# A change to a kernel

A Trainium2 kernel in raw Bass. Each change is traced through the code before it is run; then its result is given, and at the end why.

## The inputs

The reference program's inputs, by name, type and shape:

~~~text
x: float32 [2, 1024, 256]
ctx_1024: float32 [2, 77, 256]
L0_xattn_w_q: float32 [256, 256]
L0_xattn_w_k: float32 [256, 256]
L0_xattn_w_v: float32 [256, 256]
L0_xattn_w_o: float32 [256, 256]
L0_ffn_gate_w: float32 [8, 256]
L0_ffn_w1: float32 [8, 256, 256]
L0_ffn_w2: float32 [8, 256, 256]
L0_ffn_w3: float32 [8, 256, 256]
L0_ffn_sw1: float32 [256, 256]
L0_ffn_sw2: float32 [256, 256]
L0_ffn_sw3: float32 [256, 256]
L0_ffn_expert_bias: float32 [8]
~~~

## The kernel

This version passes the check below. Parts that the changes do not touch are left out, as marked.

~~~python
import numpy as np
import concourse.bass as bass
from concourse import mybir
F32 = mybir.dt.float32
F32R = mybir.dt.float32r
BF16 = mybir.dt.bfloat16
I32 = mybir.dt.int32
U32 = mybir.dt.uint32
ALU = mybir.AluOpType
ACT = mybir.ActivationFunctionType
AXX = mybir.AxisListType.X
P = 128
BATCH, SEQ, DIM = 2, 1024, 256
KEYS, HEADS = 77, 16
HD = DIM // HEADS
TOKENS = BATCH * SEQ
TILES = TOKENS // P
TILES_PER_BATCH = SEQ // P
KT = DIM // P
EXPERTS, TOPK = 8, 2
EPS = 1e-5
BANK = 512
HEADS_PER_BANK = 4
BANK_COLS = HEADS_PER_BANK * KEYS
HALF_COLS = HEADS * KEYS // 2
CHUNKS = -(-HEADS * KEYS // P)
WHOLE_CHUNKS, CHUNK_REST = divmod(HEADS * KEYS, P)
PCOLS = CHUNKS * P
VHEADS = 3
VN = CHUNKS * VHEADS
# ... lines 31 to 38 stand in the diff
EXPERT, SCORE, ID_EVEN, ID_ODD = DIM, DIM + 2, DIM + 4, DIM + 5
ROW = DIM + 6
ROW_BUFS = 8
LIST_BUFS = 4
RESULTS = TOPK * TOKENS
TILES_B = TOPK * TOKENS // P + EXPERTS - 1
PART = 512
PARTS = (EXPERTS + 1) * EW // PART
PART_ORDER = tuple(range(EXPERTS * EW // PART, PARTS)) + tuple(range(EXPERTS * EW // PART))
SHARED_PARTS = EW // PART
# ... lines 49 to 62 stand in the diff
    for g, (first, n) in enumerate(GROUPS):
        if first + n - 1 == t:
            return g
    return None
def placed_in(i):
    for g, (first, n) in enumerate(GROUPS):
# ... lines 69 to 71 left out
def group_of(t):
    return max(g for g, (first, _) in enumerate(GROUPS) if first <= t)
def shared_tile(n):
# ... lines 75 to 89 stand in the diff
    return t.rearrange("p (a b) -> p a b", a=a)
def layer_kernel(nc, x, xt, ctxt, wqt, wkt, wvt, wot, gatet, bias, wffn, out):
# ... lines 92 to 110 left out
    wq, attn, attn_t = attn_both[:, :], attn_both[:, 0:DIM], attn_both[:, DIM:2 * DIM]
    gate = sb("gate", KT * EXPERTS)
    bias_b = sb("bias_b", EXPERTS)
    w_stage = sb("w_stage", STAGES * PART)
    w_hi = sb("w_hi", (EXPERTS + 1) * EW, F32R)
    w_lo = sb("w_lo", (EXPERTS + 1) * EW, F32R)
    k_hi = sb("k_hi", BATCH * 2 * BANK_COLS, F32R)
    k_lo = sb("k_lo", BATCH * 2 * BANK_COLS, F32R)
    vals = sb("vals", BATCH * VN * HV)
    ident = sb("ident", P)
    mean_of = sb("mean_of", P)
# ... lines 122 to 125 left out
    silu_table = sb("silu_table", 1)
# ... lines 127 to 142 left out
    probs, probs_t = sb("probs", PCOLS), sb("probs_t", PCOLS)
# ... lines 144 to 148 left out
    mask_sum = sb("mask_sum", (len(GROUPS) + 1) * EXPERTS, BF16)
    dest = sb("dest", TILES * TOPK, I32)
    counts, counts_i = sb("counts", EXPERTS), sb("counts_i", EXPERTS, I32)
    over = sb("over", EXPERTS * TILES)
    n_tiles, end_tile = sb("n_tiles", EXPERTS), sb("end_tile", EXPERTS)
# ... lines 154 to 159 stand in the diff
    v_rows = v_rows0[:, :], act_s[:, 0:CHUNKS * HD]
    is_mine, shares = sb("is_mine", TOPK), sb("shares", TOPK)
    share, place = sb("share", TILES_B), sb("place", TILES_B, I32)
    list_rows = probs[:, 0:LIST_BUFS * ROW]
    y_rows = probs_t[:, 0:2 * DIM]
    passed = probs_t[:, 2 * DIM:2 * DIM + TILES_B * EXPERTS]
    passed_n = probs_t[:, 2 * DIM + TILES_B * EXPERTS:2 * DIM + 2 * TILES_B * EXPERTS]
    sum_tiles = w_hi[:, 0:TILES * TOPK * DIM].bitcast(F32).rearrange("p (t w) -> p t w", t=TILES)
# ... lines 168 to 174 stand in the diff
        "x0_in x1_in x2_in x3_in xt0_in xt1_in xt2_in xt3_in ctx_in wk_in wq_in wv_in wo_in gate_in bias_in "
        "w_in0 w_in1 w_in2 w_in3 split_hi split_lo "
        "filled masked pads_done k_ps k_high k_low k_masked head_rows v_ps v_out v_stored v_in0 v_in1 v_done "
        "mean_ps centred "
        "ln1_step rstd1_done q_ps q_high q_low s_ps maxed peak_ps peak_out shifted exped pt_ps pt_out "
# ... lines 180 to 188 stand in the diff
    links_of = [2 + 2 * n + 6 for _, n in GROUPS]
    links_before = [sum(links_of[:g]) for g in range(len(GROUPS))]
    with nc.Block() as block:
        @block.sync
        def _(sp):
# ... lines 194 to 202 left out
            sp.wait_ge(s["filled"], 17)
            for b in range(BATCH):
                to = v3(v_rows[b], CHUNKS)
# ... lines 206 to 212 left out
            for n, part in enumerate(PART_ORDER):
# ... lines 214 to 217 left out
                sp.dma_start(w_stage[:, cols(n % STAGES, PART)],
                             wffn[:, cols(part, PART)]).then_inc(w_in[n % STAGES], 16)
# ... lines 220 to 222 left out
            for e in range(EXPERTS):
                n_rows = sp.value_load(counts_i[0:1, e:e + 1], min_val=0, max_val=TOKENS)
                sp.dma_start(lists[bass.ds(n_rows + e * REGION, P), :], pad_rows[:, :]).then_inc(s["pad_out"], 16)
# ... lines 226 to 244 left out
                sp.dma_start(out_tiles[:, t:t + tiles, :], resid_tiles[:, t:t + tiles, :]).then_inc(s["c_out"], 16)
            sp.wait_ge(s["c_out"], 16 * len(SUM_GROUPS))
        @block.gpsimd
        def _(pool):
# ... lines 249 to 267 left out
            pool.tensor_tensor(head_mask[:, :], head_of[:, 0:HEADS_PER_BANK], head_of[:, HEADS_PER_BANK:],
                               ALU.add).then_inc(s["masked"], 1)
# ... lines 270 to 287 left out
            def norm_scale(t):
                pool.wait_ge(s["ln2_step"], 4 * (t + 1))
                pool.tensor_tensor(rstd2[:, t:t + 1], ve2[:, t:t + 1], minus_half[:, :],
                                   ALU.pow).then_inc(s["rstd2_done"], 1)
                pool.wait_ge(s["rstd2_done"], 2 * t + 1)
                pool.tensor_tensor(shift2[:, t:t + 1], minus_mean[:, t:t + 1], rstd2[:, t:t + 1],
                                   ALU.mult).then_inc(s["rstd2_done"], 1)
            def scatter(t):
                slot = t % ROW_BUFS
                pool.wait_ge(s["dest_done"], group_of(t) + 1)
                for k in range(TOPK):
                    n = t * TOPK + k
# ... lines 300 to 327 stand in the diff
            for j in range(TILES_B):
                par = j % 2
                pool.wait_ge(s["b_y"], j + 1)
# ... lines 331 to 336 stand in the diff
            act.dma_start(wq[:, :], wqt).then_inc(s["wq_in"], 16)
            act.dma_start(wv, wvt).then_inc(s["wv_in"], 16)
            act.dma_start(gate[:, :], gatet).then_inc(s["gate_in"], 16)
            act.dma_start(bias_b[:, :], bias.partition_broadcast(P)).then_inc(s["bias_in"], 16)
            def copied(to, source, ready, value, done):
                act.wait_ge(s[ready], value)
                act.activation(to, source, ACT.Copy).then_inc(s[done], 1)
# ... lines 344 to 348 left out
            def exponentials(i, g):
# ... lines 350 to 352 left out
                act.activation(v3(probs[:, cols(g, HALF_COLS)], 2),
                               v3(psum[:, 2 * g * BANK:2 * (g + 1) * BANK], 2)[:, :, 0:BANK_COLS],
# ... lines 355 to 361 stand in the diff
                    act.activation(w_hi[:, cols(PART_ORDER[n], PART)], w_stage[:, cols(n % STAGES, PART)],
                                   ACT.Copy).then_inc(s["split_hi"], 1)
            def tokens_t(t):
                copied(x2_t[:, cols(t)], r_b[:, 0:DIM], "t2_ps", t + 1, "t2_out")
            def logits(t):
                g = group_ending(t)
                if g is not None:
                    act.wait_ge(s["gate_ps"], t + 1)
                    n = GROUPS[g][1] * EXPERTS
                    act.activation(th[:, 0:n], r_b[:, LOGIT_COL:LOGIT_COL + n], ACT.Tanh,
                                   scale=0.5).then_inc(s["tanh_g"], 1)
            def normed_rows(t):
                slot = t % ROW_BUFS
                act.wait_ge(s["rstd2_done"], 2 * t + 2)
# ... lines 376 to 390 stand in the diff
                gates = hidden_b[n % 2][:, 0:DIM]
                if shared_tile(n) is not None:
                    act.activation(act_s[:, :], gates, ACT.Silu).then_inc(s["b_silu"], 1)
                else:
                    j = n - EARLY
                    act.wait_ge(s["b_meta"], j + 1)
# ... lines 397 to 406 stand in the diff
                    need(act, b_out[j % 2], (j - j % 2) * 8)
                    act.activation(y_rows[:, cols(j % 2)], y_b[:, 0:DIM], ACT.Copy,
                                   scale=share[:, j:j + 1]).then_inc(s["b_y"], 1)
            copied(q_hi[:, :], q_b[:, 0:DIM], "q_ps", 1, "q_high")
            copied(v_raw, o_b[0:KEYS, 0:BATCH * DIM], "v_ps", 1, "v_out")
            act.wait_ge(s["v_out"], 1)
# ... lines 413 to 451 stand in the diff
        @block.vector
        def _(dve):
            tt, stt, ts = dve.tensor_tensor, dve.scalar_tensor_tensor, dve.tensor_scalar
            def values(b):
                dve.wait_ge(s[f"v_in{b}"], 32)
                to = v3(vals[:, cols(b, VN * HV)], VN)
                source = v3(v_rows[b], CHUNKS)
# ... lines 459 to 461 left out
                dve.tensor_copy(to[:, :, HD:HV], val_mask[:, :].unsqueeze(2)).then_inc(s["v_done"], 1)
# ... lines 463 to 478 left out
            def stats_variance(t):
                dve.wait_ge(s["ln1_step"], 3 * t + 2)
                ts(ve1[:, t:t + 1], mv1[:, 2 * t + 1:2 * t + 2], EPS, None, ALU.add).then_inc(s["ln1_step"], 1)
            def residual(t):
                x1 = resid[:, cols(t)]
                dve.wait_ge(s["o_ps"], t + 1)
                tt(x1, x1, a_b[:, 0:DIM], ALU.add).then_inc(s["x1_done"], 1)
# ... lines 486 to 494 left out
            def divided(t):
                heads = v3(o_b[:, 0:HEADS * HV], HEADS)
                dve.wait_ge(s["pv_ps"], t + 1)
                dve.reciprocal(row_inv[:, :].unsqueeze(2), heads[:, :, HD:HV]).then_inc(s["inv_done"], 1)
                dve.wait_ge(s["inv_done"], t + 1)
                tt(v3(attn[:, :], HEADS), heads[:, :, 0:HD],
                   row_inv[:, :].unsqueeze(2).to_broadcast([P, HEADS, HD]), ALU.mult).then_inc(s["normed"], 1)
# ... lines 502 to 504 left out
            def route_choice(g):
                n, done, w = GROUPS[g][1], links_before[g], GROUPS[g][1] * EXPERTS
                step = s["route_step"]
                dve.wait_ge(s["tanh_g"], g + 1)
                if g == 0:
                    dve.wait_ge(s["bias_in"], 16)
                ts(score[:, 0:w], th[:, 0:w], 0.5, 0.5, ALU.mult, ALU.add).then_inc(step, 1)
                dve.wait_ge(step, done + 1)
                tt(v3(ranked[:, 0:w], n), v3(score[:, 0:w], n),
                   bias_b[:, :].unsqueeze(1).to_broadcast([P, n, EXPERTS]), ALU.add).then_inc(step, 1)
                dve.wait_ge(step, done + 2)
                for u in range(n):
                    dve.max(top8[:, cols(u, EXPERTS)], ranked[:, cols(u, EXPERTS)]).then_inc(step, 1)
                for u in range(n):
                    dve.wait_ge(step, done + 3 + u)
                    dve.max_index(top8_i[:, cols(u, EXPERTS)], top8[:, cols(u, EXPERTS)],
                                  ranked[:, cols(u, EXPERTS)]).then_inc(step, 1)
            def route_masks(g):
                first, n = GROUPS[g]
                slot, done, w = first % ROW_BUFS, links_before[g] + 2 + 2 * n, n * EXPERTS
# ... lines 525 to 535 left out
                dve.wait_ge(step, done + 2)
# ... lines 537 to 539 left out
                tt(v3(mask[:, first * EXPERTS:first * EXPERTS + w], n), hot[:, :, 0, :], hot[:, :, 1, :],
                   ALU.add).then_inc(step, 1)
                dve.wait_ge(step, done + 4)
                dve.tensor_reduce(meta[:, :, SCORE:SCORE + TOPK],
                                  picked[:, 0:2 * w].rearrange("p (t k e) -> p t k e", t=n, k=TOPK),
                                  axis=AXX, op=ALU.add).then_inc(step, 1)
                with nc.allow_low_precision(reason="counts of at most sixteen are exact in bf16"):
                    dve.tensor_reduce(mask_sum[:, cols(g + 1, EXPERTS)],
                                      mask[:, 0:first * EXPERTS + w].rearrange("p (t e) -> p e t", e=EXPERTS),
                                      axis=AXX, op=ALU.add).then_inc(step, 1)
            def ranks_picked(g):
                first, n = GROUPS[g]
                w = n * EXPERTS
                hot = onehot[:, 0:2 * w].rearrange("p (t k e) -> p t k e", t=n, k=TOPK)
                to = picked_r[:, 0:2 * w].rearrange("p (t k e) -> p t k e", t=n, k=TOPK)
                dve.wait_ge(s["rank_ps"], g + 1)
                tt(to, hot, v3(a_b[:, RANK_COL:RANK_COL + w], n).unsqueeze(2)
                   .to_broadcast([P, n, TOPK, EXPERTS]), ALU.mult).then_inc(s["rank_read"], 1)
            def placed(g):
                first, n = GROUPS[g]
                slot, w = first % ROW_BUFS, n * EXPERTS
                meta = rows[:, slot * ROW:(slot + n) * ROW].rearrange("p (t c) -> p t c", t=n)
                to = picked_r[:, 0:2 * w].rearrange("p (t k e) -> p t k e", t=n, k=TOPK)
                dve.tensor_copy(meta[:, :, EXPERT:EXPERT + TOPK], v3(chosen[:, 0:n * TOPK], n)).then_inc(s["place_step"], 1)
                dve.wait_ge(s["rank_read"], g + 1)
                dve.tensor_reduce(v3(ranks2[:, 0:n * TOPK], n), to, axis=AXX, op=ALU.add).then_inc(s["place_step"], 1)
                dve.tensor_copy(meta[:, :, ID_EVEN:ID_ODD + 1],
                                ids[:, first:first + n].unsqueeze(2).to_broadcast([P, n, 2])).then_inc(s["place_step"], 1)
                dve.wait_ge(s["place_step"], 4 * g + 3)
                stt(dest_f[:, 0:n * TOPK], chosen[:, 0:n * TOPK], float(REGION), ranks2[:, 0:n * TOPK],
                    ALU.mult, ALU.add).then_inc(s["place_step"], 1)
# ... lines 571 to 576 stand in the diff
            dve.wait_ge(s["head_rows"], 1)
            ts(v3(of_head[:, :], HEADS_PER_BANK), head_row[:, :].unsqueeze(2)
               .to_broadcast([P, HEADS_PER_BANK, KEYS]), -1.0, None, ALU.mult).then_inc(s["head_rows"], 1)
            dve.wait_ge(s["k_high"], 1)
            stt(k_raw_lo, r_b[:, 0:2 * BATCH * KEYS], float(HD) ** -0.5, k_raw_hi.bitcast(F32),
                ALU.mult, ALU.subtract).then_inc(s["k_low"], 1)
            dve.wait_ge(s["mean_ps"], 1)
            tt(v3(wq_c[:, :], KT), v3(wq[:, :], KT), a_b[:, 0:DIM].unsqueeze(1).to_broadcast([P, KT, DIM]),
               ALU.subtract).then_inc(s["centred"], 1)
# ... lines 586 to 592 left out
            for i in range(TILES):
# ... lines 594 to 597 left out
                dve.wait_ge(s["s_ps"], i + 1)
                if i == 0:
                    dve.wait_ge(s["filled"], 17)
# ... lines 601 to 618 left out
                if placing is not None:
                    placed(placing)
                g = group_ending(i - 4)
                if g is not None and GROUPS[g][1] == 4:
                    route_masks(g)
                g = group_ending(i - 3)
                if g is not None:
# ... lines 626 to 637 stand in the diff
                dve.wait_ge(s["b_silu"], n + 1)
                need(dve, s["b_ht_ps"], n - 1)
                to, up = hid[:, cols(par)], hidden_b[par][:, DIM:2 * DIM]
                if shared_tile(n) is not None:
                    tt(to, act_s[:, :], up, ALU.mult).then_inc(s["b_hid"], 1)
                else:
                    j = n - EARLY
                    stt(to, up, share[:, j:j + 1], act_s[:, :], ALU.mult, ALU.mult).then_inc(s["b_hid"], 1)
            def h_low(n):
                dve.wait_ge(s["b_h_high"], n + 1)
                tt(h_lo[:, :], ht_b[:, 0:DIM], h_hi[:, :].bitcast(F32), ALU.subtract).then_inc(s["b_h_low"], 1)
            def shared_added(n):
                dve.wait_ge(s["b_y_ps"], n + 1)
                acc = resid[:, cols(shared_tile(n))]
                tt(acc, acc, y_b[:, 0:DIM], ALU.add).then_inc(s["b_added"], 1)
# ... lines 653 to 658 left out
            def my_share(j):
# ... lines 660 to 664 left out
                tt(place[:, j:j + 1], list_rows[:, a:a + 1], is_mine[:, 1:2], ALU.add).then_inc(s["b_share"], 1)
                dve.wait_ge(s["b_share"], 2 * (j + 1))
                tt(share[:, j:j + 1], shares[:, 0:1], shares[:, 1:2], ALU.add).then_inc(s["b_meta"], 1)
            def step_b(n):
                h_low(n)
                m = n + 3
# ... lines 671 to 711 stand in the diff
            dve.tensor_copy(counts_i[:, :], r_b[:, COUNT_COL:COUNT_COL + EXPERTS]).then_inc(s["counted"], 1)
            dve.tensor_copy(counts[:, :], r_b[:, COUNT_COL:COUNT_COL + EXPERTS]).then_inc(table, 1)
            ranks_picked(last)
            placed(last)
# ... lines 716 to 720 left out
            dve.tensor_reduce(n_tiles[:, :], v3(over[:, :], EXPERTS), axis=AXX, op=ALU.add).then_inc(table, 1)
            dve.wait_ge(table, 3)
            dve.tensor_tensor_scan(end_tile[:, :], ones_e[:, :], n_tiles[:, :], 0.0,
                                   ALU.mult, ALU.add).then_inc(table, 1)
            dve.wait_ge(table, 4)
            tt(v3(passed, TILES_B), iota_j[:, :].unsqueeze(2).to_broadcast([P, TILES_B, EXPERTS]),
               end_tile[:, :].unsqueeze(1).to_broadcast([P, TILES_B, EXPERTS]), ALU.is_ge).then_inc(table, 1)
            step_b(4)
            dve.wait_ge(table, 5)
            dve.tensor_reduce(expert_f[:, :], v3(passed, TILES_B), axis=AXX, op=ALU.add).then_inc(table, 1)
            tt(v3(passed_n, TILES_B), v3(passed, TILES_B),
               n_tiles[:, :].unsqueeze(1).to_broadcast([P, TILES_B, EXPERTS]), ALU.mult).then_inc(table, 1)
            dve.wait_ge(table, 7)
            dve.tensor_reduce(before_f[:, :], v3(passed_n, TILES_B), axis=AXX, op=ALU.add).then_inc(table, 1)
            dve.wait_ge(table, 8)
            tt(row_f[:, :], iota_j[:, :], before_f[:, :], ALU.subtract).then_inc(table, 1)
# ... lines 737 to 739 left out
            stt(row_f[:, :], row_f[:, :], float(P), before_f[:, :], ALU.mult, ALU.add).then_inc(table, 1)
            dve.wait_ge(table, 11)
            ts(row_i[:, :], row_f[:, :], float(EXPERTS * REGION), None, ALU.min).then_inc(table, 1)
            ts(column_i[:, :], expert_f[:, :], float(EXPERTS - 1), float(EW), ALU.min, ALU.mult).then_inc(table, 1)
# ... lines 744 to 759 stand in the diff
            mm = pe.matmul
            def product(to, stationary, moving, start=True, stop=True, group=True):
                (ah, al), (bh, bl) = stationary, moving
                mm(to, ah, bl, start=start, stop=False, skip_group_check=not group)
                mm(to, al, bh, start=False, stop=False, skip_group_check=not group)
                return mm(to, ah, bh, start=False, stop=stop and group, skip_group_check=not group)
            def transposed(to, source):
                for kt in range(KT):
                    last = pe.transpose(to[:, cols(kt, P)], source[:, cols(kt, P)], ident[:, :])
                return last
            def values():
                pe.wait_ge(s["wv_in"], 16)
                for b in range(BATCH):
                    for kt in range(KT):
                        last = mm(o_b[0:KEYS, cols(b)], ctx_t[:, cols(kt * BATCH + b, KEYS)], wv[:, cols(kt)],
                                  start=kt == 0, stop=kt == KT - 1)
                last.then_inc(s["v_ps"], 1)
            def queries(t):
# ... lines 778 to 781 left out
                for half in range(2):
                    for kt in range(KT):
                        last = mm(q_b[:, cols(half, P)], wq_c[:, kt * DIM + half * P:kt * DIM + (half + 1) * P],
                                  x_t[:, t * DIM + kt * P:t * DIM + (kt + 1) * P], start=kt == 0, stop=kt == KT - 1)
                last.then_inc(s["q_ps"], 1)
# ... lines 787 to 796 stand in the diff
                        k = [v[band, cols(batch * 2 + half, BANK_COLS)] for v in (k_hi, k_lo)]
                        last = product(bank[2 * r + half][:, 0:BANK_COLS], q, k, group=False)
                last.then_inc(s["s_ps"], 1)
            def peaks(t):
                pe.wait_ge(s["maxed"], t + 1)
                pe.transpose(a_b[:, PEAK_COL:PEAK_COL + P], row_max[:, :], ident[:, :]).then_inc(s["peak_ps"], 1)
            def shifted(t):
# ... lines 804 to 806 left out
                for g in range(4):
                    tile = slice(32 * g, 32 * (g + 1))
                    last = mm(bank[g][:, 0:BANK_COLS], peak_t[tile, :], of_head[tile, :], start=False, stop=True,
                              skip_group_check=True)
# ... lines 811 to 817 stand in the diff
                batch = t // TILES_PER_BATCH
                if t % TILES_PER_BATCH == 0:
                    pe.wait_ge(s["v_done"], (VHEADS + 1) * (batch + 1))
                for c in range(lo, hi):
                    if c % 4 == 0:
                        pe.wait_ge(s["pt_out"], 3 * t + c // 4 + 1)
                    last = mm(o_b[:, head_base(c) * HV:(head_base(c) + VHEADS) * HV],
                              probs_t[:, cols(c, P)], vals[:, cols(batch * CHUNKS + c, VHEADS * HV)],
                              start=c == 0, stop=c == CHUNKS - 1, skip_group_check=True)
                if hi == CHUNKS:
                    last.then_inc(s["pv_ps"], 1)
            def attn_transposed(t):
                pe.wait_ge(s["normed"], t + 1)
                need(pe, s["x1_done"], t)
                transposed(a_b, attn).then_inc(s["at_ps"], 1)
            def projected(t):
                if t == 0:
                    pe.wait_ge(s["wo_in"], 16)
                pe.wait_ge(s["at_out"], t + 1)
                for kt in range(KT):
                    last = mm(a_b[:, 0:DIM], attn_t[:, cols(kt, P)], wo[:, cols(kt)],
                              start=kt == 0, stop=kt == KT - 1)
                last.then_inc(s["o_ps"], 1)
            def normed_transposed(t):
                pe.wait_ge(s["xn2_done"], t + 1)
                g = group_of(t)
                if GROUPS[g][0] == t:
                    need(pe, s["tanh_g"], g)
                slot = t % ROW_BUFS
                transposed(r_b, rows[:, slot * ROW:slot * ROW + DIM]).then_inc(s["t2_ps"], 1)
            def gates(t):
                if t == 0:
                    pe.wait_ge(s["gate_in"], 16)
                pe.wait_ge(s["t2_out"], t + 1)
                a = LOGIT_COL + (t - GROUPS[group_of(t)][0]) * EXPERTS
                for kt in range(KT):
                    last = mm(r_b[:, a:a + EXPERTS], x2_t[:, t * DIM + kt * P:t * DIM + (kt + 1) * P],
                              gate[:, cols(kt, EXPERTS)], start=kt == 0, stop=kt == KT - 1)
                last.then_inc(s["gate_ps"], 1)
            def ranks(g):
                first, n = GROUPS[g]
                pe.wait_ge(s["x1_done"], PROJECTED[g])
                need(pe, s["peak_out"], min(first + n + (5 if n == 4 else 4), TILES))
                w = n * EXPERTS
                pe.wait_ge(s["route_step"], links_before[g] + links_of[g])
                mm(a_b[:, RANK_COL:RANK_COL + w], upper[:, :], mask[:, first * EXPERTS:first * EXPERTS + w],
                   start=True, stop=False)
                if g:
                    mm(v3(a_b[:, RANK_COL:RANK_COL + w], n), ones[:, :],
                       mask_sum[:, cols(g, EXPERTS)].unsqueeze(1).to_broadcast([P, n, EXPERTS]),
                       start=False, stop=False)
                for u in range(n - 1):
                    left = n - 1 - u
                    last = mm(v3(a_b[:, RANK_COL + (u + 1) * EXPERTS:RANK_COL + w], left), ones[:, :],
                              mask[:, cols(first + u, EXPERTS)].unsqueeze(1).to_broadcast([P, left, EXPERTS]),
                              start=False, stop=u == n - 2)
                last.then_inc(s["rank_ps"], 1)
# ... lines 875 to 880 stand in the diff
                for kt in range(KT):
                    last = mm(r_b[:, cols(half, BATCH * KEYS)],
                              wk[:, kt * DIM + half * P:kt * DIM + (half + 1) * P],
# ... lines 884 to 890 stand in the diff
            pe.wait_ge(s["centred"], 1)
            queries(0)
            values()
            for i in range(TILES):
# ... lines 895 to 900 stand in the diff
                peaks(i)
                if live(i - 1):
                    attended(i - 1, VALUE_SPLIT, CHUNKS)
                shifted(i)
                g = placed_in(i)
                if g is not None:
# ... lines 907 to 926 stand in the diff
                if shared_tile(n) is not None:
                    return EXPERTS * EW
# ... lines 929 to 938 stand in the diff
            ahead = [EXPERTS * EW]
            def hidden_transposed(n):
                pe.wait_ge(s["b_hid"], n + 1)
                transposed(ht_b, hid[:, cols(n % 2)]).then_inc(s["b_ht_ps"], 1)
            def down(n, column):
                pe.wait_ge(s["b_h_low"], n + 1)
                for kt in range(KT):
                    last = product(y_b[:, 0:DIM], [v[:, cols(kt, P)] for v in (h_hi, h_lo)],
                                   [v[:, bass.ds(column + KT * UP + kt * DIM, DIM)] for v in (w_hi, w_lo)],
                                   start=kt == 0, stop=kt == KT - 1)
                last.then_inc(s["b_y_ps"], 1)
            def step_b(n):
                hidden_transposed(n)
                if n + 3 < ITEMS and shared_tile(n + 3) is None:
                    if n + 3 == EARLY:
                        pe.wait_ge(s["split_lo"], PARTS * (PART // PIECE))
                        pe.wait_ge(s["table_step"], TABLE_LINKS)
                    rows_transposed(n + 3 - EARLY)
                if n + 2 < ITEMS:
                    gate_up(n + 2, ahead[0])
                column = first_column(n)
                if n + 3 < ITEMS:
                    ahead[0] = first_column(n + 3)
# ... lines 962 to 983 stand in the diff
            counted()
            down(2, shared)
            for n in range(3, ITEMS):
# ... lines 987 to 991 left out
def kernel(**inputs):
# ... lines 993 to 1002 left out
    shared = expert(a["ffn_sw1"], a["ffn_sw3"], a["ffn_sw2"])
# ... lines 1004 to 1022 left out
~~~

## The check

Each version is built for the chip and then run in the instruction-level simulator with its race detector on. The run must end, and the outputs must be finite and agree with the reference within bounds. A version can fail by a data race, a semaphore race, a deadlock, NaN or inf, wrong values, a read of memory that it has not written, or a refusal by the build. The simulator fills memory that was never written with NaN and refuses most reads of bytes that still belong to an earlier tile.

## Change 1, to the kernel above

~~~diff
--- before.py
+++ after.py
@@ -31,8 +31,11 @@
 VW = VHEADS * HD
 HV = HD + 1
 VALUE_SPLIT = 8
-SPLIT_FROM, SPLIT_PARTS = 2, 3
-SCATTERS = {9: (0,), 10: (1,), 11: (2, 3), 13: (4, 5), 14: (6, 7, 8), 15: (9,)}
+SPLIT_FROM, SPLIT_PARTS = 2, (3, 3, 3, 3, 3, 3, 3, 2, 2, 2)
+SCATTERS = {9: (0,), 10: (1,), 11: (2,), 12: (3,), 13: (4, 5), 14: (6, 7), 15: (8, 9)}
+SHARED_SPLIT = {13: (0, 1), 15: (2, 3)}
+SPLIT_BESIDE = {2: 6, 3: 7, 4: 8, 13: 9, 17: 10, 21: 11, 25: 12, 48: 13, 49: 14, 50: 15}
+HOME = (2, 3, 0, 1, 4, 5, 2, 3, 4, 5, 2, 3, 4, 5, 2, 3)
 UP = 2 * DIM
 EW = KT * UP + KT * DIM
 REGION = TOKENS + P
@@ -49,14 +52,17 @@
 STAGES = 4
 PIECE = 256
 GROUPS = ((0, 4), (4, 4), (8, 2), (10, 2), (12, 2), (14, 2))
-PROJECTED = (7, 11, 12, 14, 15, 16)
+PROJECTED = (7, 11, 12, 14, 16, 16)
 EARLY = 9
 ITEMS = TILES + TILES_B
 LAST_EXPERT = EARLY + TILES_B - 1
+POOL_SUMS = 4
 SUM_GROUPS = ((0, 2), (2, 2), (4, 2), (6, 2), (8, 1), (9, 2), (11, 2), (13, 2), (15, 1))
 LOGIT_COL, COUNT_COL = DIM, DIM + 32
 RANK_COL, PEAK_COL = DIM, DIM + P
 TABLE_LINKS = 13
+WARM_UP = 7
+TURNED_BANK = (0, 2, 3)
 def head_base(c):
     return min(P * c // KEYS, HEADS - VHEADS)
 def group_ending(t):
@@ -75,15 +81,20 @@
     if n < EARLY:
         return n
     return n - TILES_B if n > LAST_EXPERT else None
-def shared_before(n):
-    return min(n, EARLY) + max(n - LAST_EXPERT - 1, 0)
+def item_of(t):
+    return t if t < EARLY else t + TILES_B
+def split_beside(n):
+    return SPLIT_BESIDE.get(n)
 def need(eng, semaphore, value):
     if value > 0:
         eng.wait_ge(semaphore, value)
 def live(t):
     return 0 <= t < TILES
 def parts_at(i):
-    return [n for n in range(PARTS) if n // SPLIT_PARTS + SPLIT_FROM == i]
+    if not 0 <= i - SPLIT_FROM < len(SPLIT_PARTS):
+        return []
+    done = sum(SPLIT_PARTS[:i - SPLIT_FROM])
+    return list(range(done, done + SPLIT_PARTS[i - SPLIT_FROM]))
 def cols(n, width=DIM):
     return bass.ds(n * width, width)
 def v3(t, a):
@@ -154,6 +165,10 @@
     expert_f, before_f, row_f = (sb(n, TILES_B) for n in ("expert_f", "before_f", "row_f"))
     column_i, row_i = sb("column_i", TILES_B, I32), sb("row_i", TILES_B, I32)
     x2_hi, x2_lo = sb("x2_hi", 2 * DIM, F32R), sb("x2_lo", 2 * DIM, F32R)
+    homes = [[v[:, a:a + DIM] for v in pair] for pair, a in (
+        ((x2_hi, x2_lo), 0), ((x2_hi, x2_lo), DIM), ((k_hi, k_lo), 0), ((k_hi, k_lo), DIM),
+        ((k_hi, k_lo), 2 * BANK_COLS), ((k_hi, k_lo), 2 * BANK_COLS + DIM))]
+    shared_hi, shared_lo = ([homes[home][half] for home in HOME] for half in range(2))
     act_s, hid = sb("act_s", DIM), sb("hid", 2 * DIM)
     h_hi, h_lo = sb("h_hi", DIM, F32R), sb("h_lo", DIM, F32R)
     v_raw = hid[0:KEYS, 0:BATCH * DIM]
@@ -168,7 +183,7 @@
     psum = nc.alloc_psum_tensor("psum", [P, 8 * BANK], F32)
     bank = [psum[:, n * BANK:(n + 1) * BANK] for n in range(8)]
     o_b, q_b, a_b, r_b = bank[4:8]
-    hidden_b, ht_b, y_b = (bank[3], bank[0]), bank[1], bank[2]
+    hidden_b, ht_b, y_b = (bank[1], bank[0]), bank[3], bank[2]
     score_view = (psum[:, 0:4 * BANK].rearrange("p (g c) -> p g c", g=4)[:, :, 0:BANK_COLS]
                   .rearrange("p g (h k) -> p g h k", k=KEYS))
     s = {name: nc.alloc_semaphore(name) for name in (
@@ -180,9 +195,9 @@
         "pv_ps inv_done normed at_ps at_out o_ps x1_done ln2_step rstd2_done xn2_done "
         "t2_ps t2_out gate_ps tanh_g route_step rank_ps rank_read place_step dest_done "
         "scat0 scat1 scat2 scat3 scat4 scat5 scat6 scat7 counts_ps counted table_step pad_out "
-        "b_in0 b_in1 b_in2 b_in3 b_t_ps b_x_high b_x_low b_h_ps b_silu b_hid b_ht_ps b_h_high b_h_low b_y_ps "
+        "x2_high x2_low b_in0 b_in1 b_in2 b_in3 b_t_ps b_x_high b_x_low b_h_ps b_silu b_hid b_ht_ps b_h_high b_h_low b_y_ps "
         "b_added b_y b_mine b_share b_meta b_out0 b_out1 "
-        "c_in0 c_in1 c_in2 c_in3 c_in4 c_in5 c_in6 c_in7 c_in8 c_first c_sum c_out").split()}
+        "c_in0 c_in1 c_in2 c_in3 c_in4 c_in5 c_in6 c_in7 c_in8 c_pool c_first c_sum c_out").split()}
     w_in, scat = [s[f"w_in{n}"] for n in range(STAGES)], [s[f"scat{n}"] for n in range(ROW_BUFS)]
     b_in, b_out = [s[f"b_in{n}"] for n in range(LIST_BUFS)], [s["b_out0"], s["b_out1"]]
     c_in = [s[f"c_in{n}"] for n in range(len(SUM_GROUPS))]
@@ -300,28 +315,31 @@
                     pool.indirect_dma_start(
                         lists, bass.IndirectOffsetOnAxis(ap=dest[:, n:n + 1], axis=0),
                         rows[:, cols(slot, ROW)], None).then_inc(scat[slot], 16)
-            def low_parts(i):
-                for n in parts_at(i):
-                    pool.wait_ge(s["split_hi"], n + 1)
-                    for piece in range(PART // PIECE):
-                        to = bass.ds(PART_ORDER[n] * PART + piece * PIECE, PIECE)
-                        of = bass.ds((n % STAGES) * PART + piece * PIECE, PIECE)
-                        pool.tensor_tensor(w_lo[:, to], w_stage[:, of], w_hi[:, to].bitcast(F32),
-                                           ALU.subtract).then_inc(s["split_lo"], 1)
+            def low_part(n):
+                pool.wait_ge(s["split_hi"], n + 1)
+                for piece in range(PART // PIECE):
+                    to = bass.ds(PART_ORDER[n] * PART + piece * PIECE, PIECE)
+                    of = bass.ds((n % STAGES) * PART + piece * PIECE, PIECE)
+                    pool.tensor_tensor(w_lo[:, to], w_stage[:, of], w_hi[:, to].bitcast(F32),
+                                       ALU.subtract).then_inc(s["split_lo"], 1)
             query_scale(0)
             for i in range(TILES):
                 if live(i - 2):
                     norm_scale(i - 2)
+                parts = parts_at(i)
+                for n in parts[:2]:
+                    low_part(n)
                 if live(i + 1):
                     query_scale(i + 1)
+                for n in parts[2:]:
+                    low_part(n)
                 for t in SCATTERS.get(i, ()):
                     scatter(t)
-                low_parts(i)
             norm_scale(TILES - 2)
             scatter(10)
             scatter(11)
+            norm_scale(TILES - 1)
             scatter(12)
-            norm_scale(TILES - 1)
             scatter(13)
             scatter(14)
             scatter(15)
@@ -331,6 +349,13 @@
                 pool.indirect_dma_start(
                     results, bass.IndirectOffsetOnAxis(ap=place[:, j:j + 1], axis=0),
                     y_rows[:, cols(par)], None).then_inc(b_out[par], 16)
+            for g in range(POOL_SUMS):
+                t, tiles = SUM_GROUPS[g]
+                rows_b = sum_tiles[:, t:t + tiles, :]
+                pool.wait_ge(c_in[g], 16)
+                for u in range(tiles):
+                    pool.tensor_tensor(x2_t[:, cols(t + u)], rows_b[:, u, 0:DIM], rows_b[:, u, DIM:],
+                                       ALU.add).then_inc(s["c_pool"], 1)
         @block.scalar
         def _(act):
             act.dma_start(ctx_t, ctxt).then_inc(s["ctx_in"], 16)
@@ -355,7 +380,7 @@
                                ACT.Exp, scale=rstd1[:, i:i + 1]).then_inc(s["exped"], 1)
             def probs_out(i, g):
                 n = min(BANK, PCOLS - BANK * g)
-                copied(probs_t[:, BANK * g:BANK * g + n], bank[g][:, 0:n], "pt_ps", 3 * i + g + 1, "pt_out")
+                copied(probs_t[:, BANK * g:BANK * g + n], bank[TURNED_BANK[g]][:, 0:n], "pt_ps", 3 * i + g + 1, "pt_out")
             def high_parts(i):
                 for n in parts_at(i):
                     act.wait_ge(w_in[n % STAGES], 16 * (n // STAGES + 1))
@@ -376,15 +401,17 @@
                 need(act, scat[slot], 16 * TOPK * (t // ROW_BUFS))
                 act.activation(rows[:, slot * ROW:slot * ROW + DIM], resid[:, cols(t)], ACT.Identity,
                                scale=rstd2[:, t:t + 1], bias=shift2[:, t:t + 1]).then_inc(s["xn2_done"], 1)
-            def x_high(n):
-                par, t = n % 2, shared_tile(n)
-                if t is not None:
-                    need(act, s["b_h_ps"], n - 1)
-                    source = x2_t[:, cols(t)]
-                else:
-                    act.wait_ge(s["b_t_ps"], n - EARLY + 1)
-                    source = q_b[:, 0:DIM]
-                act.activation(x2_hi[:, cols(par)], source, ACT.Copy).then_inc(s["b_x_high"], 1)
+            def shared_high(t):
+                act.wait_ge(s["t2_out"], t + 1)
+                before = [u for u in range(t) if HOME[u] == HOME[t]]
+                if before:
+                    act.wait_ge(s["b_h_ps"], item_of(before[-1]) + 1)
+                elif HOME[t] >= 2:
+                    act.wait_ge(s["s_ps"], TILES_PER_BATCH * (HOME[t] // 2))
+                act.activation(shared_hi[t], x2_t[:, cols(t)], ACT.Copy).then_inc(s["x2_high"], 1)
+            def x_high(j):
+                act.wait_ge(s["b_t_ps"], j + 1)
+                act.activation(x2_hi[:, cols(j % 2)], q_b[:, 0:DIM], ACT.Copy).then_inc(s["b_x_high"], 1)
             def silu(n):
                 act.wait_ge(s["b_h_ps"], n + 1)
                 need(act, s["b_hid"], n)
@@ -397,10 +424,13 @@
                     act.activation(act_s[:, :], gates, ACT.Silu, scale=share[:, j:j + 1]).then_inc(s["b_silu"], 1)
             def step_b(n):
                 copied(h_hi[:, :], ht_b[:, 0:DIM], "b_ht_ps", n + 1, "b_h_high")
-                if n + 3 < ITEMS:
-                    x_high(n + 3)
+                if n + 3 < ITEMS and shared_tile(n + 3) is None:
+                    x_high(n + 3 - EARLY)
                 if n + 2 < ITEMS:
                     silu(n + 2)
+                beside = split_beside(n)
+                if beside is not None:
+                    shared_high(beside)
                 if shared_tile(n) is None:
                     j = n - EARLY
                     act.wait_ge(s["b_y_ps"], n + 1)
@@ -413,39 +443,41 @@
             act.dma_start(value_rows.rearrange("b (h k) d -> k b h d", k=KEYS),
                           v_raw.rearrange("k (b h d) -> k b h d", b=BATCH, d=HD)).then_inc(s["v_stored"], 16)
             for i in range(TILES):
+                if live(i - 3):
+                    tokens_t(i - 3)
                 high_parts(i)
+                for t in SHARED_SPLIT.get(i, ()):
+                    shared_high(t)
+                if live(i - 3):
+                    logits(i - 3)
                 peaks(i)
+                if live(i - 2):
+                    normed_rows(i - 2)
                 exponentials(i, 0)
                 exponentials(i, 1)
                 if live(i + 1):
                     copied(q_hi[:, :], q_b[:, 0:DIM], "q_ps", i + 2, "q_high")
-                if i == TILES - 1:
-                    x_high(0)
-                    x_high(1)
-                if live(i - 2):
-                    normed_rows(i - 2)
-                probs_out(i, 0)
                 if live(i - 1):
                     copied(attn_t[:, :], a_b[:, 0:DIM], "at_ps", i, "at_out")
+                probs_out(i, 0)
                 probs_out(i, 1)
                 probs_out(i, 2)
-                if live(i - 2):
-                    tokens_t(i - 2)
-                    logits(i - 2)
+            tokens_t(TILES - 3)
+            act.activation(silu_table[:, :], silu_table[:, :], ACT.Silu)
+            shared_high(4)
+            shared_high(5)
+            normed_rows(TILES - 2)
             silu(0)
-            normed_rows(TILES - 2)
-            x_high(2)
+            copied(attn_t[:, :], a_b[:, 0:DIM], "at_ps", TILES, "at_out")
+            logits(TILES - 3)
+            tokens_t(TILES - 2)
             silu(1)
-            copied(attn_t[:, :], a_b[:, 0:DIM], "at_ps", TILES, "at_out")
-            tokens_t(TILES - 2)
             copied(h_hi[:, :], ht_b[:, 0:DIM], "b_ht_ps", 1, "b_h_high")
-            x_high(3)
+            normed_rows(TILES - 1)
             silu(2)
-            normed_rows(TILES - 1)
+            tokens_t(TILES - 1)
+            logits(TILES - 1)
             copied(h_hi[:, :], ht_b[:, 0:DIM], "b_ht_ps", 2, "b_h_high")
-            tokens_t(TILES - 1)
-            x_high(4)
-            logits(TILES - 1)
             silu(3)
             for n in range(2, ITEMS):
                 step_b(n)
@@ -571,6 +603,10 @@
                 dve.wait_ge(s["place_step"], 4 * g + 4)
                 dve.tensor_copy(dest[:, first * TOPK:(first + n) * TOPK],
                                 dest_f[:, 0:n * TOPK]).then_inc(s["dest_done"], 1)
+            def shared_low(t):
+                dve.wait_ge(s["x2_high"], t + 1)
+                tt(shared_lo[t], x2_t[:, cols(t)], shared_hi[t].bitcast(F32),
+                   ALU.subtract).then_inc(s["x2_low"], 1)
             dve.wait_ge(s["masked"], 1)
             dve.tensor_reduce(head_row[:, :], ident[:, :].rearrange("p (g j) -> p j g", g=4)[:, 0:HEADS_PER_BANK, :],
                               axis=AXX, op=ALU.add).then_inc(s["head_rows"], 1)
@@ -626,12 +662,12 @@
                     route_choice(g)
                     if GROUPS[g][1] == 2:
                         route_masks(g)
-            def x_low(n):
-                par = n % 2
-                dve.wait_ge(s["b_x_high"], n + 1)
-                t = shared_tile(n)
-                source = q_b[:, 0:DIM] if t is None else x2_t[:, cols(t)]
-                tt(x2_lo[:, cols(par)], source, x2_hi[:, cols(par)].bitcast(F32),
+                for t in SHARED_SPLIT.get(i, ()):
+                    shared_low(t)
+            def x_low(j):
+                par = j % 2
+                dve.wait_ge(s["b_x_high"], j + 1)
+                tt(x2_lo[:, cols(par)], q_b[:, 0:DIM], x2_hi[:, cols(par)].bitcast(F32),
                    ALU.subtract).then_inc(s["b_x_low"], 1)
             def hidden(n):
                 par = n % 2
@@ -671,41 +707,40 @@
                 expert = m < ITEMS and shared_tile(m) is None
                 if expert:
                     mine(m - EARLY)
-                if m < ITEMS:
-                    x_low(m)
                 if expert:
+                    x_low(m - EARLY)
                     my_share(m - EARLY)
                 if n + 2 < ITEMS:
                     hidden(n + 2)
+                beside = split_beside(n)
+                if beside is not None:
+                    shared_low(beside)
                 if shared_tile(n) is not None:
                     shared_added(n)
             before_last, last = len(GROUPS) - 2, len(GROUPS) - 1
-            x_low(0)
-            x_low(1)
             residual(TILES - 2)
             residual_mean(TILES - 2)
             residual_variance(TILES - 2)
+            divided(TILES - 1)
+            shared_low(4)
+            shared_low(5)
+            hidden(0)
             route_choice(before_last)
-            hidden(0)
-            route_masks(before_last)
-            ranks_picked(before_last)
-            divided(TILES - 1)
-            x_low(2)
-            placed(before_last)
-            hidden(1)
-            h_low(0)
             residual(TILES - 1)
             residual_mean(TILES - 1)
             residual_variance(TILES - 1)
-            x_low(3)
+            route_masks(before_last)
+            h_low(0)
+            hidden(1)
+            ranks_picked(before_last)
+            placed(before_last)
             hidden(2)
             shared_added(0)
+            route_choice(last)
             h_low(1)
-            x_low(4)
+            route_masks(last)
             shared_added(1)
             hidden(3)
-            route_choice(last)
-            route_masks(last)
             step_b(2)
             table = s["table_step"]
             dve.wait_ge(s["counts_ps"], 1)
@@ -744,16 +779,21 @@
             def summed(g):
                 t, tiles = SUM_GROUPS[g]
                 acc, rows_b = v3(resid[:, :], TILES)[:, t:t + tiles, :], sum_tiles[:, t:t + tiles, :]
+                if g < POOL_SUMS:
+                    dve.wait_ge(s["c_pool"], t + tiles)
+                    dve.wait_ge(s["b_added"], t + tiles)
+                    tt(acc, acc, v3(x2_t[:, :], TILES)[:, t:t + tiles, :], ALU.add).then_inc(s["c_sum"], 1)
+                    return
                 dve.wait_ge(c_in[g], 16)
                 dve.wait_ge(s["b_added"], t + tiles)
                 tt(acc, acc, rows_b[:, :, 0:DIM], ALU.add).then_inc(s["c_first"], 1)
-                dve.wait_ge(s["c_first"], g + 1)
+                dve.wait_ge(s["c_first"], g - POOL_SUMS + 1)
                 tt(acc, acc, rows_b[:, :, DIM:], ALU.add).then_inc(s["c_sum"], 1)
             for n in range(5, ITEMS):
                 step_b(n)
-                if n >= ITEMS - 4:
-                    summed(n - (ITEMS - 4))
-            for g in range(4, len(SUM_GROUPS)):
+                if n >= ITEMS - 2:
+                    summed(n - (ITEMS - 2))
+            for g in range(2, len(SUM_GROUPS)):
                 summed(g)
         @block.tensor
         def _(pe):
@@ -787,10 +827,10 @@
             def scores(t):
                 batch = t // TILES_PER_BATCH
                 pe.wait_ge(s["q_low"], t + 1)
-                need(pe, s["pt_out"], 3 * t)
                 if t % TILES_PER_BATCH == 0:
                     pe.wait_ge(s["k_masked"], 4 * (batch + 1))
                 for half in range(2):
+                    need(pe, s["pt_out"], 3 * t + half - 1)
                     for r in range(2):
                         band = slice(64 * r, 64 * r + 64)
                         q = [v[band, cols(half, P)] for v in (q_hi, q_lo)]
@@ -811,7 +851,7 @@
                 last.then_inc(s["shifted"], 1)
             def probs_transposed(t, lo, hi):
                 for c in range(lo, hi):
-                    last = pe.transpose(bank[c // 4][:, cols(c % 4, P)], probs[:, cols(c, P)], ident[:, :])
+                    last = pe.transpose(bank[TURNED_BANK[c // 4]][:, cols(c % 4, P)], probs[:, cols(c, P)], ident[:, :])
                     if c % 4 == 3 or c == CHUNKS - 1:
                         last.then_inc(s["pt_ps"], 1)
             def attended(t, lo=0, hi=CHUNKS):
@@ -875,6 +915,9 @@
             def counted():
                 mm(r_b[:, COUNT_COL:COUNT_COL + EXPERTS], ones[:, :],
                    mask_sum[:, cols(len(GROUPS), EXPERTS)]).then_inc(s["counts_ps"], 1)
+            pe.wait_ge(s["filled"], 3)
+            for _ in range(WARM_UP):
+                mm(bank[0][:, 0:P], mean_of[:, :], mean_of[:, :])
             pe.wait_ge(s["ctx_in"], 16)
             pe.wait_ge(s["wk_in"], 16)
             for half in range(2):
@@ -884,7 +927,6 @@
                               ctx_t[:, cols(kt, BATCH * KEYS)], start=kt == 0, stop=kt == KT - 1)
             last.then_inc(s["k_ps"], 1)
             pe.wait_ge(s["wq_in"], 16)
-            pe.wait_ge(s["filled"], 3)
             for kt in range(KT):
                 last = mm(a_b[:, 0:DIM], mean_of[:, :], wq[:, cols(kt)], start=kt == 0, stop=kt == KT - 1)
             last.then_inc(s["mean_ps"], 1)
@@ -895,6 +937,8 @@
                 scores(i)
                 if live(i - 1):
                     attended(i - 1, 0, VALUE_SPLIT)
+                if live(i - 3):
+                    gates(i - 3)
                 if i == 0:
                     pe.wait_ge(s["masked"], 1)
                     pe.wait_ge(s["filled"], 17)
@@ -907,20 +951,18 @@
                     ranks(g)
                 if live(i + 1):
                     queries(i + 1)
+                if live(i - 2):
+                    normed_transposed(i - 2)
                 pe.wait_ge(s["exped"], 2 * i + 1)
                 probs_transposed(i, 0, 4)
                 if live(i - 1):
                     attn_transposed(i - 1)
                 pe.wait_ge(s["exped"], 2 * i + 2)
                 probs_transposed(i, 4, CHUNKS)
-                if live(i - 2):
-                    normed_transposed(i - 2)
                 if live(i - 1):
                     projected(i - 1)
-                if live(i - 2):
-                    gates(i - 2)
             def rows_transposed(j):
-                pe.wait_ge(s["b_x_low"], EARLY + j)
+                need(pe, s["b_x_low"], j)
                 pe.wait_ge(b_in[j % LIST_BUFS], 16 * (j // LIST_BUFS + 1))
                 transposed(q_b, list_rows[:, cols(j % LIST_BUFS, ROW)]).then_inc(s["b_t_ps"], 1)
             def first_column(n):
@@ -929,10 +971,15 @@
                 j = n - EARLY
                 return pe.value_load(column_i[0:1, j:j + 1], min_val=0, max_val=(EXPERTS - 1) * EW)
             def gate_up(n, column):
-                par = n % 2
-                pe.wait_ge(s["b_x_low"], n + 1)
+                t = shared_tile(n)
+                if t is None:
+                    pe.wait_ge(s["b_x_low"], n - EARLY + 1)
+                    x = [v[:, cols((n - EARLY) % 2)] for v in (x2_hi, x2_lo)]
+                else:
+                    pe.wait_ge(s["x2_low"], t + 1)
+                    x = shared_hi[t], shared_lo[t]
                 for kt in range(KT):
-                    last = product(hidden_b[par], [v[:, cols(par * KT + kt, P)] for v in (x2_hi, x2_lo)],
+                    last = product(hidden_b[n % 2], [v[:, cols(kt, P)] for v in x],
                                    [v[:, bass.ds(column + kt * UP, UP)] for v in (w_hi, w_lo)],
                                    start=kt == 0, stop=kt == KT - 1)
                 last.then_inc(s["b_h_ps"], 1)
@@ -962,22 +1009,23 @@
                 down(n, column)
             shared = EXPERTS * EW
             pe.wait_ge(s["split_lo"], SHARED_PARTS * (PART // PIECE))
+            attended(TILES - 1)
             gate_up(0, shared)
-            attended(TILES - 1)
-            ranks(len(GROUPS) - 2)
-            gate_up(1, shared)
             attn_transposed(TILES - 1)
             normed_transposed(TILES - 2)
-            hidden_transposed(0)
+            gates(TILES - 3)
             projected(TILES - 1)
             gates(TILES - 2)
+            gate_up(1, shared)
+            hidden_transposed(0)
             gate_up(2, shared)
+            normed_transposed(TILES - 1)
+            ranks(len(GROUPS) - 2)
             down(0, shared)
+            gates(TILES - 1)
             hidden_transposed(1)
-            normed_transposed(TILES - 1)
+            gate_up(3, shared)
             down(1, shared)
-            gates(TILES - 1)
-            gate_up(3, shared)
             hidden_transposed(2)
             gate_up(4, shared)
             ranks(len(GROUPS) - 1)
~~~

### Trace

1. The diff in order.
- Constants: SPLIT_PARTS becomes a tuple; SCATTERS, SHARED_SPLIT, SPLIT_BESIDE, HOME, PROJECTED[4]=16, POOL_SUMS, WARM_UP, TURNED_BANK.
- Helpers: `item_of`, `split_beside`, `parts_at`.
- Buffers: `homes` over x2_hi/lo and k_hi/k_lo; `hidden_b=(bank1,bank0)`, `ht_b=bank3`.
- Semaphores: x2_high, x2_low, c_pool.
- Pool: `low_part` order, scatter order, four sum groups into `x2_t`.
- Scalar: `shared_high`, `x_high(j)`, loop order and tail order.
- Vector: `shared_low`, `x_low(j)`, tail order, `summed`.
- Tensor: scores' waits, turned banks, warm-up, gates one trip later, tail order.

2. Part counts. EW = 2·512+2·256 = 1536, so PARTS = 9·1536/512 = 27. The tuple sums to 7·3+3·2 = 27, over i = 2..11. PART_ORDER puts the shared parts 24..26 first. SHARED_PARTS=3, PIECE=256: the split_lo totals are 6 and 54, unchanged.

3. Shared order. ITEMS: TILES_B = 4096/128+7 = 39, ITEMS = 55, LAST_EXPERT = 47. The x2_high sequence on scalar: trip 13 gives 0,1; trip 15 gives 2,3; the tail 4,5; step_b(2)=6, 3→7, 4→8, 13→9, 17→10, 21→11, 25→12, 48→13, 49→14, 50→15. Vector follows the same order. Counts t+1 match on both.

4. Homes. HOME[0]=2, [1]=3 (k batch 0), [2]=0, [3]=1 (x2), [4]=4, [5]=5 (k batch 1). Each batch spans 2·308=616 columns; 2·256=512 fits. Batch 0 needs `s_ps` ≥ 8, batch 1 ≥ 16; scores signal s_ps once per tile after both k_hi and k_lo are read. Is k_lo overwritten safely by vector? `shared_low` waits x2_high t+1, which follows the scalar's s_ps wait. That closes.

5. Reuse. t=6 home 2: before=[0], b_h_ps ≥ 1. t=7 home 3: item 1. t=8 home 4: item 4, b_h_ps ≥ 5; in scalar step_b(4), silu(6) came earlier. t=9 home 5: item 5. t=10 home 2: item 6. t=11: item 7; t=12 home 4: item 8, t=13 home 5: item_of(9)=48, so b_h_ps ≥ 49 at step_b(48), where silu(50) waited 51. t=14 home 2: item 49, ≥ 50. t=15 home 3: item 50, ≥ 51; step_b(50) silu(52) done. Item 51 is t=12, prepared at 25; item 52 is t=13, prepared at step 48 before gate_up(52) in tensor step_b(50). No cycle.

6. Homes 0,1 against expert rows. x_high(j) writes x2_hi at parity j. Expert 0 follows shared tiles 2,3 (items 2,3). x_high(0) is issued at step_b(6), after silu(7) at step 5, which waited b_h_ps ≥ 8. x_high(j) for item n+3 overwrites j-2, item n+1; silu(n+1) in step n-1 waited b_h_ps n+2. Closed. x_low runs after b_x_high.

7. q_b and rows_transposed(j): `need(pe, b_x_low, j)`: transpose j overwrites q_b after x_low j-1. For j=0, q_b was last read by q_high/q_low of tile 15, and scores(15) waited q_low ≥ 16 on this queue. Closed.

8. Turned banks. Probabilities go to banks 0, 2, 3; scores lie in banks 0..3. `probs_transposed(i,0,4)` writes bank 0 after exped 2i+1, which reads banks 0,1. c 4..7 and 8..9 go to banks 2,3 after exped 2i+2. The next scores: half 0 writes bank[2r+half], r=0,1: banks 0 and 2, with need pt_out 3t-1. Half 1 writes banks 1 and 3, with need 3t. pt_out 3t-1 means bank 0 and bank 2 of t-1 copied. Bank 1 was read by exponentials before exped. Bank 3 copied third. Closed. Does the vector engine read the score banks late (max)? maxed precedes the shift and exp. `score_view` is unchanged.

9. Tail PSUM. gate_up(0) writes hidden_b[0]=bank 1. Preceding it is attended(15), which waits pt_out up to 48; bank 1's exp reads came before exped 32. gate_up(1) writes bank 0: pt_out drained. ht_b=bank 3 and y_b=bank 2 likewise. hidden_b reuse: gate_up(2) writes bank 1 needing hidden(0) read; hidden_transposed(0) waits b_hid ≥ 1 before it. gate_up(3) follows hidden_transposed(1). Good. ht_b reuse: hidden_transposed(1) overwrites bank 3 after h_low(0): down(0) waits b_h_low 1. hidden_transposed(2) follows down(1). y_b: down(1) overwrites y_b after shared_added(0); lines of `down` show no such wait.
 The chain: down(1) waits b_h_low ≥ 2; vector issues shared_added(0) before h_low(1). The h_low(1) increment comes after, and vector is strict FIFO. down(2) follows counted(); shared_added(1) precedes hidden(3), and hidden(3) precedes h_low(2) in step_b(2). Closed.

10. r_b (normed_transposed, tokens, logits, gates). In trip i: gates(i-3) first, then normed_transposed(i-2) overwrites r_b 0:256. gates waits t2_out i-2, so tokens_t(i-3) has read it. Bank conflict: gates(i-3) writes bank r_b while scalar reads? tokens_t(i-3) is finished. logits(i-3) waits gate_ps, then reads r_b, while normed_transposed(i-2) writes the same bank.
 `if GROUPS[g][0] == t: need(pe, s["tanh_g"], g)`. logits reads only at group end t=i-3; normed_transposed(i-2) is then the first of the next group, so the wait applies. Closed. tokens_t(i-3) reads r_b during trip i before gates(i-3). Fine.

11. Tail r_b. Tensor: normed_transposed(14) waits xn2_done 15; group 5 begins at 14, so tanh_g ≥ 5 is needed, which is logits(13) for group 4 (12,13). Here TILES-3 = 13, and gates(TILES-3) is issued after normed_transposed(14) on tensor. tanh_g is incremented by scalar's logits only at group endings: t=3,7,9,11,13,15. `need(pe, tanh_g, 5)` demands five of them.

12. group_of(14) = 5, as GROUPS[5]=(14,2) and GROUPS[5][0]=14. The tail reads `normed_transposed(TILES - 2)` then `gates(TILES - 3)`. But in the loop, trip i=15 issues normed_transposed(13) and gates(12); so normed_transposed(14) and gates(13) remain for the tail. logits(13) does `act.wait_ge(s["gate_ps"], 14)`, gate_ps 14 coming from gates(13). Tensor waits tanh_g ≥ 5 before gates(13) may issue; scalar waits gate_ps ≥ 14 before the fifth tanh. Is any other tanh increment possible? Only logits carries tanh_g in the printed lines.

13. Can the step 10 loop pattern contradict this? In the loop, gates(i-3) precedes normed_transposed(i-2), so t=4,8,10,12 pass. Recheck the tail's start in order: attended(15), gate_up(0), attn_transposed(15), normed_transposed(14), gates(13). The tensor queue stops at `need(pe, s["tanh_g"], 5)` with tanh_g at 4. Scalar's tail order, tokens_t(13), shared_high(4), (5), normed_rows(14), silu(0), copied attn_t, `logits(TILES - 3)`, stops at gate_ps ≥ 14 with 13. Vector then stops at `route_choice(before_last)`. The cycle holds on every schedule.

14. Remaining places. Pool sums write x2_t for tiles 0..6 after `c_in[g]`; the last readers of those tiles are gates and shared_low, long past. `c_pool` totals 8 for 2+2+2+2 tiles, matching t+tiles. c_first counts g-3, a matching reset. Warm-up matmuls write bank 0 on mean_of after filled 3; the omitted fill lines decide which buffer that covers, but the same wait guarded mean_of before. Banks 0..3 are next written by scores(0) on the same queue.

15. Weighing: homes, banks and counts close. The tail cycle of step 12 is certain and lies on the main path, so the forecast is a hang: tensor waits for the fifth tanh, which needs a matmul queued behind that wait.

Verdict before the run: it deadlocks (chance of passing: 3 in 100).

### Result

The version deadlocked.

~~~text
DeadlockException: Deadlock detected!
simulate(): machine quiescent with 55 timeline(s) still parked — deadlock:
  core 0 I-1216: parked on SemWait { wait: SyncWait { sync_type: semaphore, id: 157, ant_name: Some("ln2_step"), wait_mode: sem_ge_imm, wait_value: Some(64), wait_reg: None }, receive_overhead_ns: 35 }
  core 0 I-122: parked on SemWait { wait: SyncWait { sync_type: semaphore, id: 178, ant_name: Some("counted"), wait_mode: sem_ge_imm, wait_value: Some(1), wait_reg: None }, receive_overhead_ns: 0 }
  core 0 I-1831: parked on SemWait { wait: SyncWait { sync_type: semaphore, id: 162, ant_name: Some("gate_ps"), wait_mode: sem_ge_imm, wait_value: Some(14), wait_reg: None }, receive_overhead_ns: 8 }
  core 0 I-2910: parked on SemWait { wait: SyncWait { sync_type: semaphore, id: 163, ant_name: Some("tanh_g"), wait_mode: sem_ge_imm, wait_value: Some(5), wait_reg: None }, receive_overhead_ns: 7 }
[cut]
~~~

## Trying a fix

Step 12 found this fault: `tanh_g` at 5 is the tensor wait in `normed_transposed(TILES - 2)`, and `gate_ps` at 14 is the scalar wait in `logits(TILES - 3)`. The repair must queue `gates(TILES - 3)` first, as the loop does. The message is cut.

~~~diff
--- before.py
+++ after.py
@@ -1013,6 +1013,6 @@
             gate_up(0, shared)
             attn_transposed(TILES - 1)
+            gates(TILES - 3)
             normed_transposed(TILES - 2)
-            gates(TILES - 3)
             projected(TILES - 1)
             gates(TILES - 2)
~~~

`gates(13)` needs only `t2_out` at 14, which the scalar tail supplies first. Then `gate_ps` reaches 14, the fifth tanh follows, and the transpose of tile 14 may overwrite `r_b`. `attn_transposed(15)` and `gate_up(0)` stay ahead of the scalar waits that need them. The later tail orders, recounted, also close. The main risk is a race in the reused homes or the final sums that the hang hid, partly through left-out lines. Chance of passing: 84 in 100.

The patched version passed the check.

The pass confirms that exchanging the two tail calls cures the cycle, and that none of the races the forecast feared in the homes or final sums shows in this check; the patched version was not run on a chip. It adds no wait and keeps the whole change. The transpose of tile 14 now follows the `t2_out` wait of `gates(13)`. By the code, `gates(TILES - 3)` could also stand directly before `attn_transposed(TILES - 1)`; that was not run.

## Why change 1 failed

The rule comes from the code and from queue order: a wait cannot be met by an instruction queued behind it, directly or through another engine.

Before the change, trip 15 ran `gates(i - 2)` and `logits(i - 2)` inside the loop, so tile 13 was ahead of the tail.

A chip would be harmed too: the Trainium skill's TensorE page keeps matmuls in program order, and its hang page lists unsatisfiable waits as a hang cause.

The trace in hindsight. The forecast of a deadlock was right. Steps 11 and 12 decided it, and step 13 placed the stops. The result confirms the tensor and scalar waits by value; the vector stop is consistent with the park on `ln2_step`, whose last increments are queued behind `route_choice(before_last)`.

Step 14 is false where it says that the Pool sums write x2_t "for tiles 0..6": the first four entries of `SUM_GROUPS` cover tiles 0 to 7, eight in all, as its own `c_pool` total of 8 requires.

Step 14 also rested on left-out fill lines for `mean_of`, and step 8 on left-out vector lines for the score reads. The patched version keeps the homes, banks and Pool sums, and it passed.

To carry over. When a software-pipelined stage is moved one trip later, rewrite the hand-unrolled tail as a list per engine and check that each stage still precedes the wait it feeds through another engine, especially at group boundaries such as tile 13 to 14.
